# A change to a kernel

A Trainium2 kernel in raw Bass. Each change is traced through the code before it is run; then its result is given, and at the end why.

## The kernel

This version passes the check below. Parts that the changes do not touch are left out, as marked.

~~~python
import concourse.bass as bass
from concourse import mybir
from contextlib import ExitStack
F32 = mybir.dt.float32
BF16 = mybir.dt.bfloat16
ALU = mybir.AluOpType
ACT = mybir.ActivationFunctionType
AX = mybir.AxisListType
P = 128
C = 256
CK = C // P
CH = 512
TT = CH // P
HEADS, KVH, HD = 16, 4, 16
REP = HEADS // KVH
KW = KVH * HD
NE = 8
DI, DS, DTR = 512, 16, 16
DM = DI // P
TAPS = 4
HALO = TAPS - 1
WIN = CH + 2 * HALO
UNITS = DM * DS
class Phase:
# ... lines 25 to 28 left out
    def sb(self, name, shape, dtype=F32):
        return self.ctx.enter_context(self.nc.sbuf_tensor(f"{self.tag}_{name}", shape, dtype))
    def sem(self, name):
        self.sems.append(self.nc.alloc_semaphore(f"{self.tag}_{name}"))
        return self.sems[-1]
    def __exit__(self, *exc):
        if exc[0] is None:
# ... lines 36 to 39 left out
def looped(eng, n, body):
    if n > 1:
        with eng.Fori(0, n - 1) as i:
            body(i, False)
    body(n - 1, True)
def hold(eng, sem, value, passed):
    eng.wait_ge(sem, value)
    eng.sem_inc(passed, 1)
def rows(ap, i):
    return ap[bass.ds(i * CH, CH), :].rearrange("(t p) c -> p t c", p=P)
def cols(ap, i):
    return ap[:, bass.ds(i * CH, CH)].rearrange("(m p) t -> p m t", p=P)
def make_constants(nc, ident):
    with Phase(nc, "const") as ph:
        made = ph.sem("made")
        with nc.Block() as block:
            @block.gpsimd
            def _(pool):
                nc.gpsimd.memset(ident[:, :], 0.0).then_inc(made, 1)
                pool.wait_ge(made, 1)
                nc.gpsimd.affine_select(out=ident[:, :], in_=ident[:, :], compare_op=ALU.not_equal, fill=1.0,
                                        base=0, pattern=[[-1, P]], channel_multiplier=1).then_inc(made, 1)
                pool.wait_ge(made, 2)
def ffn_in(nc, tag, psum, ident, x, t_out, qp, kp, v_out, w_norm, wqT, wkT, wvT, B, S):
    NC = S // CH
    n_chunks = B * NC
    STORES = 16 * (TT + 3 * (CK + 1))
    with Phase(nc, tag) as ph:
        sb, sem = ph.sb, ph.sem
# ... lines 69 to 88 left out
        dve_passed, sp_passed = sem("dve_passed"), sem("sp_passed")
# ... lines 90 to 92 left out
        stored = sem("stored")
        with nc.Block() as block:
            @block.sync
            def _(sp):
# ... lines 97 to 101 left out
                def chunk(i, last):
                    if not last:
# ... lines 104 to 108 left out
                    b, token = i // NC, bass.ds((i % NC) * CH, CH)
                    for t in range(TT):
                        sp.dma_start(v_out[bass.ds(b * KVH, KVH), bass.ds((i % NC) * CH + t * P, P), :]
                                     .rearrange("g p d -> p g d"),
                                     vs[:, t, :].rearrange("p (g d) -> p g d", g=KVH)).then_inc(stored, 16)
                    for part, done in enumerate((high, mid, low)):
                        sp.wait_ge(done, 2 * (i + 1))
                        for m in range(CK):
                            heads = bass.ds(b * HEADS + m * (P // HD), P // HD)
                            sp.dma_start(qp[heads, part, :, token], q3[:, part, m, :]).then_inc(stored, 16)
                        sp.dma_start(kp[bass.ds(b * KVH, KVH), part, :, token], k3[:, part, :]).then_inc(stored, 16)
                looped(sp, n_chunks, chunk)
                sp.wait_ge(t_stored, 16 * n_chunks)
                sp.wait_ge(stored, STORES * n_chunks)
            @block.vector
            def _(dve):
                def norm(i):
# ... lines 126 to 128 left out
                    hold(dve, stats, 2 * TT * i + TT, dve_passed)
# ... lines 130 to 151 left out
                def split(i):
                    dve.wait_ge(q_ps, i + 1)
                    dve.wait_ge(high, 2 * i + 1)
                    nc.vector.tensor_tensor(qr[:, :, :], psum[:, 2:4, :], q3[:, 0, :, :], ALU.subtract).then_inc(rest, 1)
                    dve.wait_ge(high, 2 * i + 2)
                    nc.vector.tensor_tensor(kr[:, :], psum[0:KW, 4, :], k3[:, 0, :], ALU.subtract).then_inc(rest, 1)
                    dve.wait_ge(stored, STORES * i)
                    dve.wait_ge(mid, 2 * i + 1)
                    nc.vector.tensor_tensor(q3[:, 2, :, :], qr[:, :, :], q3[:, 1, :, :], ALU.subtract).then_inc(low, 1)
                    dve.wait_ge(mid, 2 * i + 2)
                    nc.vector.tensor_tensor(k3[:, 2, :], kr[:, :], k3[:, 1, :], ALU.subtract).then_inc(low, 1)
                norm(0)
                def chunk(i, last):
                    if not last:
                        norm(i + 1)
                    split(i)
                looped(dve, n_chunks, chunk)
            @block.tensor
            def _(pe):
                pe.wait_ge(w_in, 64)
                def chunk(i, last):
                    pe.wait_ge(aT_sb, CK * i)
                    for t in range(TT):
                        pe.wait_ge(a_ready, TT * i + t + 1)
                        for k in range(CK):
                            ins = nc.tensor.transpose(psum[:, k, t * P:(t + 1) * P], an[:, t, k * P:(k + 1) * P],
                                                      ident[:, :])
                    ins.then_inc(aT_ps, 1)
# ... lines 180 to 182 left out
                    for m in range(CK):
                        for k in range(CK):
                            ins = nc.tensor.matmul(psum[:, 2 + m, :], wq[:, k, m * P:(m + 1) * P], aT[:, k, :],
                                                   start=k == 0, stop=k == CK - 1)
                    ins.then_inc(q_ps, 1)
                    for k in range(CK):
                        ins = nc.tensor.matmul(psum[0:KW, 4, :], wk[:, k, :], aT[:, k, :],
                                               start=k == 0, stop=k == CK - 1)
                    ins.then_inc(k_ps, 1)
                    for t in range(TT):
                        for k in range(CK):
                            ins = nc.tensor.matmul(psum[:, 5, t * KW:(t + 1) * KW], aT[:, k, t * P:(t + 1) * P],
                                                   wv[:, k, :], start=k == 0, stop=k == CK - 1)
                    ins.then_inc(v_ps, 1)
                looped(pe, n_chunks, chunk)
            @block.scalar
            def _(act):
# ... lines 200 to 204 left out
                def chunk(i, last):
# ... lines 206 to 209 left out
                    if not last:
                        root(i + 1)
                    act.wait_ge(q_ps, i + 1)
                    act.wait_ge(stored, STORES * i)
                    nc.scalar.activation(q3[:, 0, :, :], psum[:, 2:4, :], ACT.Copy).then_inc(high, 1)
                    act.wait_ge(k_ps, i + 1)
                    nc.scalar.activation(k3[:, 0, :], psum[0:KW, 4, :], ACT.Copy).then_inc(high, 1)
                    act.wait_ge(v_ps, i + 1)
                    nc.scalar.activation(vs[:, :, :], psum[:, 5, 0:TT * KW].rearrange("p (t n) -> p t n", n=KW),
                                         ACT.Copy).then_inc(v_ready, 1)
                    act.wait_ge(rest, 2 * i + 1)
                    nc.scalar.activation(q3[:, 1, :, :], qr[:, :, :], ACT.Copy).then_inc(mid, 1)
                    act.wait_ge(rest, 2 * i + 2)
                    nc.scalar.activation(k3[:, 1, :], kr[:, :], ACT.Copy).then_inc(mid, 1)
                root(0)
                looped(act, n_chunks, chunk)
PARTS = 6 * HD
SROWS = PARTS + 3
VW = 32
NEG = -3.0e38
def attention(nc, tag, psum, ident, qp, kp, v_in, ao, B, S):
    NT_Q = S // P
# ... lines 232 to 296 stand in the diff
                        src = qp[bass.ds(it * REP, REP), 0:n, :, :]
                        sp.dma_start(q[row:row + n * HD, :, :], src.rearrange("h p d t -> (p d) h t")).then_inc(loaded[par], 16)
                        for r in range(n):
                            sp.dma_start(k[row + r * HD:row + (r + 1) * HD, :],
                                         kp[bass.ds(it, 1), 3 - n, :, :].rearrange("o d t -> (o d) t")).then_inc(loaded[par], 16)
                        row += n * HD
                    sp.dma_start(v[:, :, 0:HD], v_in[bass.ds(it, 1), :, :].rearrange("o (n p) d -> p (o n) d", p=P)
                                 ).then_inc(loaded[par], 16)
                def put_maxima(it, par):
# ... lines 306 to 335 stand in the diff
                            hold(pool, e_ready, E0 + 2 * (it * NB + s + 1), pool_passed)
                            part = E[:, s % PB, :, off:off + P]
                            nc.gpsimd.affine_select(out=part, in_=part, compare_op=ALU.is_ge, fill=0.0, base=0,
                                                    pattern=[[0, REP], [1, P]], channel_multiplier=-1).then_inc(masked, 1)
                phase_steps(pool, step)
# ... lines 341 to 413 stand in the diff
                        off = max(diag(s), 0) * P
                        def score(h):
                            if h % 2 == 0:
                                pe.wait_ge(e_ready, E0 + 2 * (it * NB + s) + h // 2 - 1)
                            ins = nc.tensor.matmul(psum[:, h, off:CH], k[:, kb * P:(kb + 1) * P],
# ... lines 419 to 447 stand in the diff
                    act.wait_ge(mT_ps, it + 1)
                    act.wait_ge(m_in, 48 * it)
                    nc.scalar.activation(m3[:, 0, :], psum[0:MROWS, turn_bank(("max", 0)), 0:P], ACT.Copy).then_inc(m_high, 1)
                def split_middle(it):
                    act.wait_ge(m_rest, it + 1)
                    nc.scalar.activation(m3[:, 1, :], mr[:, :], ACT.Copy).then_inc(m_mid, 1)
# ... lines 454 to 460 stand in the diff
                            act.wait_ge(s_ps, 2 * (it * NB + s) + hp + 1)
                            if hp == 0:
# ... lines 463 to 503 stand in the diff
                    dve.wait_ge(m_mid, it + 1)
                    nc.vector.tensor_tensor(m3[:, 2, :], mr[:, :], m3[:, 1, :], ALU.subtract).then_inc(m_low, 1)
                def normalise(it, qb):
                    dve.wait_ge(oT_ps, it * NQB + qb + 1)
                    o = psum[:, turn_bank(("out", qb)), :].rearrange("p (t h d) -> p t h d", t=TT, h=REP)
                    dve.wait_ge(normed, it * NQB + qb)
                    nc.vector.reciprocal(rec[:, :, :], o[:, :, :, HD]).then_inc(recip, 1)
                    dve.wait_ge(recip, it * NQB + qb + 2)
                    dve.wait_ge(stored, 16 * (it * NQB + qb))
                    nc.vector.tensor_tensor(on[:, :, :, :], o[:, :, :, 0:HD],
                                            rec[:, :, :].unsqueeze(3).to_broadcast([P, TT, REP, HD]), ALU.mult
                                            ).then_inc(normed, 1)
                dve.wait_ge(recip, 1)
                for s in range(NB):
# ... lines 518 to 535 stand in the diff
    ADDED0 = 6
    with Phase(nc, tag) as ph:
        sb, sem = ph.sb, ph.sem
        aos = sb("aos", [P, TT, C])
        ts = sb("ts", [P, TT, C])
        xs = [sb(f"xs{p}", [P, TT, C]) for p in range(2)]
        h = [sb(f"h{p}", [P, TT, C]) for p in range(2)]
        un = sb("un", [P, TT, C])
        aT = sb("aT", [P, CK, CH])
        uT = [sb(f"uT{p}", [P, CK, CH]) for p in range(2)]
        acc = sb("acc", [P, 2, C])
        res = sb("res", [P, TT, C])
        sq = sb("sq", [P, C])
        ss, va, ri, rs = (sb(n, [P, TT]) for n in ("ss", "va", "ri", "rs"))
        lg, ex, sel = (sb(n, [P, TT, NE]) for n in ("lg", "ex", "sel"))
        comb = [sb(f"comb{p}", [P, TT, NE]) for p in range(2)]
        gt, ge, gl, gu, above = (sb(n, [P, TT, NE, NE]) for n in ("gt", "ge", "gl", "gu", "above"))
# ... lines 553 to 560 left out
        w_in, ones, masks, sp_passed = sem("w_in"), sem("ones"), sem("masks"), sem("sp_passed")
# ... lines 562 to 566 left out
        e_ps, added, r_ready, stored = sem("e_ps"), sem("added"), sem("r_ready"), sem("stored")
        BANK_A, BANK_O, BANK_L, BANKS_E = 0, 2, 2, (4, 5, 6, 7)
        def phase_steps(eng, step):
            if n_chunks > 2:
                with eng.Fori(0, n_chunks // 2 - 1) as j:
# ... lines 572 to 575 left out
        with nc.Block() as block:
            @block.sync
            def _(sp):
                def load(i, par, first=False):
                    if not first:
                        hold(sp, aT_ps, i, sp_passed)
                        hold(sp, h_ready, 2 * i, sp_passed)
                    sp.dma_start(aos[:, :, :], rows(ao, i)).then_inc(at_in, 16)
                    sp.dma_start(ts[:, :, :], rows(t_in, i)).then_inc(at_in, 16)
                    if not first:
                        sp.wait_ge(r_ready, TT * (i - 1))
                    sp.dma_start(xs[par][:, :, :], rows(x, i)).then_inc(x_in[par], 16)
                load(0, 0, True)
# ... lines 589 to 593 left out
                def step(i, par, nxt):
                    if nxt:
                        load(i + 1, 1 - par)
                    sp.wait_ge(r_ready, TT * (i + 1))
                    sp.dma_start(rows(x_out, i), res[:, :, :]).then_inc(stored, 16)
                phase_steps(sp, step)
                sp.wait_ge(stored, 16 * n_chunks)
            @block.gpsimd
            def _(pool):
# ... lines 603 to 608 left out
            def _(pe):
                pe.wait_ge(w_in, 80)
                def project(i):
                    pe.wait_ge(at_in, 32 * (i + 1))
                    pe.wait_ge(uT_sb, CK * i)
                    for t in range(TT):
                        for k in range(CK):
                            ins = nc.tensor.transpose(psum[:, BANK_A + k, t * P:(t + 1) * P],
                                                      aos[:, t, k * P:(k + 1) * P], ident[:, :])
                    ins.then_inc(aT_ps, 1)
                    pe.wait_ge(aT_sb, CK * (i + 1))
                    pe.wait_ge(l_sb, i)
                    for t in range(TT):
                        o = psum[:, BANK_O + t // 2, (t % 2) * C:(t % 2 + 1) * C]
                        for k in range(CK):
                            ins = nc.tensor.matmul(o, aT[:, k, t * P:(t + 1) * P], wo[:, k, :],
                                                   start=k == 0, stop=k == CK - 1)
                        if t % 2:
                            ins.then_inc(o_ps, 1)
                def gate(i, par):
                    for t in range(TT):
                        pe.wait_ge(u_ready, TT * i + t + 1)
                        for k in range(CK):
                            ins = nc.tensor.transpose(psum[:, BANK_A + k, t * P:(t + 1) * P],
                                                      un[:, t, k * P:(k + 1) * P], ident[:, :])
                    ins.then_inc(uT_ps, 1)
                    pe.wait_ge(uT_sb, CK * (i + 1))
                    for t in range(TT):
                        for k in range(CK):
                            ins = nc.tensor.matmul(psum[:, BANK_L, t * NE:(t + 1) * NE], uT[par][:, k, t * P:(t + 1) * P],
                                                   wg[:, k, :], start=k == 0, stop=k == CK - 1)
                    ins.then_inc(l_ps, 1)
                def experts(i, par, tiles):
                    for t in tiles:
                        for e in range(NP):
                            n = t * NP + e
                            pe.wait_ge(added, ADDED0 + TT * NE * i + 2 * (n - 3))
                            for k in range(CK):
                                ins = nc.tensor.matmul(psum[:, BANKS_E[n % 4], :], uT[par][:, k, t * P:(t + 1) * P],
                                                       we[:, k, 2 * e:2 * e + 2, :], start=k == 0, stop=k == CK - 1)
                            ins.then_inc(e_ps, 1)
                project(0)
                gate(0, 0)
                def step(i, par, nxt):
                    if nxt:
                        project(i + 1)
                    experts(i, par, range(0, TT - 1))
                    if nxt:
                        gate(i + 1, 1 - par)
                    experts(i, par, range(TT - 1, TT))
                phase_steps(pe, step)
            @block.scalar
            def _(act):
                act.wait_ge(w_in, 80)
                def first(i, par):
# ... lines 664 to 677 left out
                    if not (isinstance(i, int) and i < 2):
                        act.wait_ge(e_ps, TT * NP * (i - 1))
# ... lines 680 to 684 left out
                first(0, 0)
                def step(i, par, nxt):
                    if nxt:
                        first(i + 1, 1 - par)
                phase_steps(act, step)
            @block.vector
            def _(dve):
# ... lines 692 to 694 left out
                def normalise(i, par):
                    for n in range(2):
                        dve.wait_ge(o_ps, 2 * i + n + 1)
                        dve.wait_ge(at_in, 32 * (i + 1))
                        nc.vector.tensor_tensor(h[par][:, 2 * n:2 * n + 2, :],
                                                psum[:, BANK_O + n, :].rearrange("p (t c) -> p t c", t=2),
# ... lines 701 to 709 left out
                def choose(i, par):
                    done = [0]
                    def did(ins):
                        ins.then_inc(gated, 1)
# ... lines 714 to 721 left out
                    did(nc.vector.reduce_max(best[:, :], lg[:, :, :], AX.X))
# ... lines 723 to 729 left out
                    did(nc.vector.reduce_sum(rank[:, :, :], above[:, :, :, :], AX.X))
# ... lines 731 to 733 left out
                    did(nc.vector.reduce_sum(den[:, :], lg[:, :, :], AX.X))
                    did(nc.vector.reciprocal(rden[:, :], den[:, :]))
                    if not (isinstance(i, int) and i < 2):
# ... lines 737 to 739 left out
                    assert done[0] == GATE
                def add_experts(i, par, tiles):
                    dve.wait_ge(comb_ready, i + 1)
                    for t in tiles:
                        for e in range(NE):
                            n = t * NE + e
                            if e % 2 == 0:
                                dve.wait_ge(e_ps, TT * NP * i + n // 2 + 1)
# ... lines 748 to 752 left out
                        if t == 0:
                            dve.wait_ge(x_in[par], 16 * (i // 2 + 1))
                            dve.wait_ge(stored, 16 * i)
# ... lines 756 to 758 left out
                normalise(0, 0)
                choose(0, 0)
                def step(i, par, nxt):
                    add_experts(i, par, range(0, 1))
                    if nxt:
                        normalise(i + 1, 1 - par)
                    add_experts(i, par, range(1, TT))
                    if nxt:
                        choose(i + 1, 1 - par)
                phase_steps(dve, step)
def mamba_in(nc, tag, psum, ident, x, base, xp, zs, w_norm, b_norm, inT, B, S):
    NC = S // CH
    n_chunks = B * NC
    with Phase(nc, tag) as ph:
        sb, sem = ph.sb, ph.sem
# ... lines 774 to 787 left out
        dve_passed, sp_passed = sem("dve_passed"), sem("sp_passed")
        s_ready, a_ready, b_ready, b_stored = sem("s_ready"), sem("a_ready"), sem("b_ready"), sem("b_stored")
        aT_ps, aT_sb, x_ps, z_ps = sem("aT_ps"), sem("aT_sb"), sem("x_ps"), sem("z_ps")
        x_ready, z_ready, stored, zeroed = sem("x_ready"), sem("z_ready"), sem("stored"), sem("zeroed")
        with nc.Block() as block:
            @block.sync
            def _(sp):
# ... lines 795 to 799 left out
                for b in range(B):
                    for at in (0, HALO + S):
                        sp.dma_start(xp[:, b, at:at + HALO].rearrange("(m p) t -> p m t", p=P), zero[:, :, :]).then_inc(zeroed, 16)
                def chunk(i, last):
# ... lines 804 to 809 left out
                    sp.dma_start(xp[:, bass.ds(i // NC, 1), bass.ds((i % NC) * CH + HALO, CH)]
                                 .rearrange("(m p) o t -> p m (o t)", p=P), xo[:, :, :]).then_inc(stored, 16)
                    hold(sp, z_ready, DM * (i + 1), sp_passed)
                    sp.dma_start(cols(zs, i), zo[:, :, :]).then_inc(stored, 16)
                looped(sp, n_chunks, chunk)
                sp.wait_ge(b_stored, 16 * n_chunks)
                sp.wait_ge(stored, 32 * n_chunks)
                sp.wait_ge(zeroed, 1 + 32 * B)
            @block.vector
            def _(dve):
# ... lines 820 to 858 left out
            def _(pe):
                pe.wait_ge(w_in, 48)
                def chunk(i, last):
                    pe.wait_ge(aT_sb, CK * i)
                    for t in range(TT):
                        pe.wait_ge(a_ready, TT * i + t + 1)
                        for k in range(CK):
                            ins = nc.tensor.transpose(psum[:, k, t * P:(t + 1) * P], an[:, t, k * P:(k + 1) * P],
# ... lines 867 to 869 left out
                    for m in range(DM):
                        for half, bank, read, made in ((0, 2, x_ready, x_ps), (1, 4, z_ready, z_ps)):
                            if not (isinstance(i, int) and i == 0 and m < 2):
                                pe.wait_ge(read, DM * i + m - 1)
                            at = half * DI + m * P
                            for k in range(CK):
                                ins = nc.tensor.matmul(psum[:, bank + m % 2, :], wi[:, k, at:at + P], aT[:, k, :],
# ... lines 877 to 885 left out
            def _(act):
# ... lines 887 to 905 left out
def mamba_scan(nc, tag, psum, ident, reverse, xp, zs, y_other, y_out, conv_w, conv_b, xprojT, dtT, dt_b, a_log, d_w, B, S):
    NC = S // CH
    N = B * NC
    BC = 2 * DS
# ... lines 910 to 912 left out
    BANK_A = 4
    bank = lambda n: 6 + n % 2
# ... lines 915 to 921 left out
    with Phase(nc, tag) as ph:
        sb, sem = ph.sb, ph.sem
# ... lines 924 to 946 left out
        sp_passed, dve_passed = sem("sp_passed"), sem("dve_passed")
        w_in, made, a_exp, a_neg = sem("w_in"), sem("made"), sem("a_exp"), sem("a_neg")
# ... lines 949 to 953 left out
        zeroed, y_read, stored = sem("zeroed"), sem("y_read"), sem("stored")
# ... lines 955 to 958 left out
        def in_steps(eng, step, start=None):
# ... lines 960 to 968 left out
                def load(i):
                    at = place(i)
                    sp.dma_start(win[:, :, :], xp[:, bass.ds(at // NC, 1), bass.ds((at % NC) * CH, WIN)]
                                 .rearrange("(m p) o t -> p m (o t)", p=P)).then_inc(win_in, 16)
                def store(i):
                    hold(sp, y_ready, DM * (i + 1), sp_passed)
                    sp.dma_start(cols(y_out, place(i)), yo[:, :, :]).then_inc(stored, 16)
# ... lines 976 to 981 left out
                def step(i, par, pending, put_off):
                    hold(sp, taps, DM * HALO * (i + 1), sp_passed)
                    load(i + 1)
                    if pending:
                        store(i - 1)
                    if reverse:
                        hold(sp, y_ready, DM * i, sp_passed)
                        sp.dma_start(zi[:, :, :], cols(zs, place(i))).then_inc(z_in, 16)
                        hold(sp, y_added, DM * (i + 1), sp_passed)
                        sp.dma_start(yi[:, :, :], cols(y_other, place(i + 1))).then_inc(y_in, 16)
                    if not put_off:
                        store(i)
# ... lines 994 to 1011 left out
                def step(i, par, pending, put_off):
                    for k, (n, m) in enumerate(UNIT):
                        pool.wait_ge(scanned, UNITS * i + k + 1)
                        if m == 0:
                            pool.wait_ge(c_sb, DS * i + n + 1)
                        pool.wait_ge(summed, SUM0 + UNITS * i + k - GB + 1)
                        nc.gpsimd.tensor_tensor(hc[:, k % GB, :], h[:, k % HB, :], cs[:, n % CB, :], ALU.mult).then_inc(hc_ready, 1)
                        if K_DU <= k < K_DU + 2 * DM and (k - K_DU) % 2 == 0:
                            times_u(i + 1, 1 - par, (k - K_DU) // 2)
# ... lines 1021 to 1113 left out
                    def split(at):
                        act.wait_ge(xp_ps, i + 1)
                        act.wait_ge(bc_rest, i)
                        nc.scalar.activation(xd[:, :], psum[0:BC + DTR, at, :], ACT.Copy).then_inc(xd_sb, 1)
                        act.wait_ge(xd_sb, i + 1)
                        nc.scalar.activation(bc[par][0:BC, :], xd[0:BC, :], ACT.Copy).then_inc(bc_high, 1)
# ... lines 1120 to 1205 left out
                    def split():
                        dve.wait_ge(bc_high, i + 1)
                        nc.vector.tensor_tensor(rest[:, :], xd[0:BC, :], bc[par][0:BC, :], ALU.subtract).then_inc(bc_rest, 1)
                        dve.wait_ge(bc_rest, i + 1)
                        nc.vector.tensor_copy(mid0[:, :], rest[:, :]).then_inc(made, 1)
# ... lines 1211 to 1277 left out
        sb, sem = ph.sb, ph.sem
# ... lines 1279 to 1282 left out
        w_in, loaded = sem("w_in"), [sem("loaded_even"), sem("loaded_odd")]
        o_ps, added, stored = sem("o_ps"), sem("added"), sem("stored")
# ... lines 1285 to 1291 left out
                def load(i, par, at):
                    sp.dma_start(ys[par][:, :, :], cols(y_in, at)).then_inc(loaded[par], 16)
                    sp.dma_start(bs[par][:, :, :], rows(base, at)).then_inc(loaded[par], 16)
# ... lines 1295 to 1297 left out
                def step(i, par):
                    sp.wait_ge(added, 2 * (i + 1))
                    sp.dma_start(rows(x_out, i), res[:, :, :]).then_inc(stored, 16)
                    load(i + 2, par, (i + 2) % n_chunks)
# ... lines 1302 to 1308 left out
                def step(i, par):
                    pe.wait_ge(loaded[par], 32 * (i // 2 + 1))
                    pe.wait_ge(added, 2 * i)
                    for t in range(TT):
                        for m in range(DM):
                            ins = nc.tensor.matmul(psum[:, 2 * par + t // 2, (t % 2) * C:(t % 2 + 1) * C],
                                                   ys[par][:, m, t * P:(t + 1) * P], wo[:, m, :], start=m == 0, stop=m == DM - 1)
                        if t % 2:
                            ins.then_inc(o_ps, 1)
# ... lines 1318 to 1320 left out
                def step(i, par):
                    dve.wait_ge(stored, 16 * i)
                    dve.wait_ge(loaded[par], 32 * (i // 2 + 1))
                    for n in range(2):
                        dve.wait_ge(o_ps, 2 * i + n + 1)
                        nc.vector.tensor_tensor(res[:, 2 * n:2 * n + 2, :],
                                                psum[:, 2 * par + n, :].rearrange("p (t c) -> p t c", t=2),
                                                bs[par][:, 2 * n:2 * n + 2, :], ALU.add).then_inc(added, 1)
                phase_steps(dve, step)
def macaron_block(nc, x, out, f, m, B, S):
    NT, N = B * S, B * S // CH
    scratch = lambda name, shape, dtype=F32: nc.dram_tensor(name, shape, dtype, kind="Internal").ap()
# ... lines 1333 to 1336 left out
    ao = scratch("ao", (NT, C))
# ... lines 1338 to 1342 left out
        psum = ctx.enter_context(nc.psum_tensor("psum", [P, 8, CH], F32))
# ... lines 1344 to 1356 left out
def kernel(**inputs):
# ... lines 1358 to 1361 left out
    B, S, _ = a["L0_attn_x"].shape
# ... lines 1363 to 1388 left out
~~~

## The check

Each version is built for the chip and then run in the instruction-level simulator with its race detector on. The run must end, and the outputs must be finite and agree with the reference within bounds. A version can fail by a data race, a semaphore race, a deadlock, NaN or inf, wrong values, a read of memory that it has not written, or a refusal by the build. The simulator fills memory that was never written with NaN and refuses most reads of bytes that still belong to an earlier tile.

## Change 1, to the kernel above

~~~diff
--- before.py
+++ after.py
@@ -232,65 +232,97 @@
     NQB = S // CH
     N = B * KVH
     MROWS = REP * NT_Q
+    NBUF = 3
+    assert N > 1 and (N - 1) % NBUF == 0
     blocks = [(qb, kb) for qb in range(NQB) for kb in range(TT * (qb + 1))]
-    pieces = [(i, h, c) for i in range(NT_Q) for h in range(REP) for c in range(0, i + 1, TT)]
-    NB, NP = len(blocks), len(pieces)
-    M_START, M_END = NB // 8, NB - max(2, NB // 10)
-    M_TURN = M_END + 1
-    before = [NP * (min(max(s, M_START), M_END) - M_START) // (M_END - M_START) for s in range(NB + 1)]
-    share = [pieces[before[s]:before[s + 1]] for s in range(NB)]
+    NB = len(blocks)
+    pieces = []
+    for i in range(NT_Q):
+        for c in range(0, i + 1, TT):
+            w = min(TT, i + 1 - c) * P
+            per = CH // w
+            pieces += [(i, c, w, range(h, h + per)) for h in range(0, REP, per)]
+    NP = len(pieces)
     PB = 4
     LAG = 2
     E0, PV0 = 1, PB - 1
+    def diag(s):
+        qb, kb = blocks[s]
+        return kb - TT * qb
     def closes(s):
         return s >= 0 and blocks[s][1] == TT * (blocks[s][0] + 1) - 1
+    M_END = NB - 5 if NB >= 10 else 1
+    M_TURN = M_END
+    M_MID = M_TURN + 1
+    span = [CH - max(diag(s), 0) * P + 64 for s in range(NB)]
+    cost = [w * len(heads) + 90 for _, _, w, heads in pieces]
+    before = [0]
+    for s in range(NB):
+        due = sum(cost) * sum(span[:s + 1]) / sum(span[:M_END])
+        n = before[-1]
+        while n < NP and sum(cost[:n + 1]) <= due + 1:
+            n += 1
+        before.append(n)
+    assert before[M_END] == NP
+    share = [pieces[before[s]:before[s + 1]] for s in range(NB)]
     uses = []
     for s in range(NB):
         uses += [("piece", n) for n in range(before[s], before[s + 1])]
-        uses += [("out", blocks[s - LAG - 1][0])] * closes(s - LAG - 1) + [("max", 0)] * (s == M_TURN)
-    uses += [("out", NQB - 1)]
+        back = s - LAG - 1
+        if back >= 0 and closes(back):
+            uses += [("out", blocks[back][0])]
+        elif back < 0 and closes(NB + back):
+            uses += [("out", NQB - 1)]
+        uses += [("max", 0)] * (s == M_TURN)
+    uses += [("gap", 0)] * (-len(uses) % 3)
     place = {use: n for n, use in enumerate(uses)}
     turn_bank = lambda use: 5 + place[use] % 3
-    last_use = lambda use: uses[place[use] - 3] if place[use] >= 3 else None
-    def last_piece(n):
-        return max((j for j in range(n) if turn_bank(("piece", j)) == turn_bank(("piece", n))), default=-1)
-    def diag(s):
-        qb, kb = blocks[s]
-        return kb - TT * qb
+    def out_of(it, qb):
+        return it - 1 if qb == NQB - 1 else it
+    def used_before(it, use):
+        n = place[use] - 3
+        for _ in range(len(uses)):
+            at, kind = (it, uses[n]) if n >= 0 else (it - 1, uses[n + len(uses)])
+            early = isinstance(it, int) and ((kind[0] == "out" and out_of(at, kind[1]) < 0) or at < -1 or (at == -1 and kind[0] == "out"))
+            if kind[0] != "gap" and not early:
+                return at, kind
+            n -= 3
+            if n < -len(uses):
+                return None
+        return None
     with Phase(nc, tag) as ph:
         sb, sem = ph.sb, ph.sem
-        Q = [sb(f"q{p}", [SROWS, REP, S], BF16) for p in range(2)]
-        K = [sb(f"k{p}", [SROWS, S], BF16) for p in range(2)]
-        V = [sb(f"v{p}", [P, S // P, VW]) for p in range(2)]
+        Q = [sb(f"q{p}", [SROWS, REP, S], BF16) for p in range(NBUF)]
+        K = [sb(f"k{p}", [SROWS, S], BF16) for p in range(NBUF)]
+        V = [sb(f"v{p}", [P, S // P, VW]) for p in range(NBUF)]
         E = sb("e", [P, PB, REP, CH])
         O = sb("o", [P, CH])
         on = sb("on", [P, TT, REP, HD])
         rec = sb("rec", [P, TT, REP])
         mask = sb("mask", [P, P], BF16)
         identb = sb("identb", [P, P], BF16)
-        mx = sb("mx", [P, MROWS, NQB])
+        mx = sb("mx", [P, REP, NT_Q, NQB])
         nm = sb("nm", [P, MROWS])
         m3 = sb("m3", [MROWS, 3, P], BF16)
         mr = sb("mr", [MROWS, P])
-        made, loaded = sem("made"), [sem("loaded_even"), sem("loaded_odd")]
+        made, loaded = sem("made"), [sem(f"loaded{p}") for p in range(NBUF)]
         m_ps, m_red, n_max, mT_ps = sem("m_ps"), sem("m_red"), sem("n_max"), sem("mT_ps")
         m_high, m_rest, m_mid, m_low, m_in = sem("m_high"), sem("m_rest"), sem("m_mid"), sem("m_low"), sem("m_in")
         sp_passed, pool_passed, pe_passed = sem("sp_passed"), sem("pool_passed"), sem("pe_passed")
         s_ps, e_ready, masked, pv = sem("s_ps"), sem("e_ready"), sem("masked"), sem("pv")
         o_sb, oT_ps, recip, normed, stored = sem("o_sb"), sem("oT_ps"), sem("recip"), sem("normed"), sem("stored")
         BANK_O = 4
+        LOADS = 160
+        N_MADE = 3 * NBUF + 2
         def phase_steps(eng, step):
-            if N > 2:
-                with eng.Fori(0, N // 2 - 1) as j:
-                    step(j * 2, 0, True, True)
-                    step(j * 2 + 1, 1, True, True)
-            step(N - 2, 0, True, False)
-            step(N - 1, 1, False, False)
+            step(0, 0, True)
+            with eng.Fori(0, (N - 1) // NBUF) as j:
+                for r in range(1, NBUF + 1):
+                    step(j * NBUF + r, r % NBUF, False)
         with nc.Block() as block:
             @block.sync
             def _(sp):
                 def load(it, par):
-                    b, g = it // KVH, it % KVH
                     q, k, v = Q[par], K[par], V[par]
                     row = 0
                     for n in (3, 2, 1):
@@ -306,30 +338,36 @@
                     for p_ in range(3):
                         sp.wait_ge((m_high, m_mid, m_low)[p_], it + 1)
                         sp.dma_start(Q[par][PARTS + p_:PARTS + p_ + 1, :, :], m3[:, p_, :]).then_inc(m_in, 16)
-                sp.wait_ge(made, 9)
-                load(0, 0)
-                load(1, 1)
+                def store(it, qb):
+                    b, g = it // KVH, it % KVH
+                    sp.wait_ge(normed, it * NQB + qb + 1)
+                    sp.dma_start(ao[bass.ds(b * S + qb * CH, CH), bass.ds(g * REP * HD, REP * HD)]
+                                 .rearrange("(t p) c -> p t c", p=P),
+                                 on[:, :, :, :].rearrange("p t h d -> p t (h d)")).then_inc(stored, 16)
+                sp.wait_ge(made, N_MADE + 1)
+                for it in range(NBUF - 1):
+                    load(it, it)
                 put_maxima(0, 0)
-                def step(it, par, nxt, ld):
-                    b, g = it // KVH, it % KVH
-                    for qb in range(NQB):
-                        if nxt and qb == NQB - 1:
-                            put_maxima(it + 1, 1 - par)
-                        sp.wait_ge(normed, it * NQB + qb + 1)
-                        sp.dma_start(ao[bass.ds(b * S + qb * CH, CH), bass.ds(g * REP * HD, REP * HD)]
-                                     .rearrange("(t p) c -> p t c", p=P),
-                                     on[:, :, :, :].rearrange("p t h d -> p t (h d)")).then_inc(stored, 16)
-                    if ld:
-                        hold(sp, pv, PV0 + (it + 1) * NB, sp_passed)
-                        load(it + 2, par)
+                def step(it, par, first):
+                    if not first:
+                        store(it - 1, NQB - 1)
+                        hold(sp, pv, PV0 + it * NB, sp_passed)
+                    load((it + 2) % N, (par + 2) % NBUF)
+                    for qb in range(NQB - 1):
+                        store(it, qb)
+                    put_maxima(it + 1, (par + 1) % NBUF)
                 phase_steps(sp, step)
+                store(N - 1, NQB - 1)
                 sp.wait_ge(stored, 16 * NQB * N)
+                sp.wait_ge(m_in, 48 * (N + 1))
+                for p in range(NBUF):
+                    sp.wait_ge(loaded[p], LOADS * len(range(p, N + 2, NBUF)))
             @block.gpsimd
             def _(pool):
-                pool.wait_ge(made, 8)
+                pool.wait_ge(made, N_MADE)
                 nc.gpsimd.affine_select(out=mask[:, :], in_=mask[:, :], compare_op=ALU.is_ge, fill=NEG, base=0,
                                         pattern=[[-1, P]], channel_multiplier=1).then_inc(made, 1)
-                def step(it, par, nxt, ld):
+                def step(it, par, first):
                     for s in range(NB):
                         if diag(s) >= 0:
                             off = diag(s) * P
@@ -341,73 +379,70 @@
             @block.tensor
             def _(pe):
                 pe.sem_inc(pv, PV0)
-                pe.wait_ge(made, 9)
+                pe.wait_ge(made, N_MADE + 1)
                 def bank_is_free(it, use):
-                    kind, n = last_use(use) or ("none", 0)
+                    found = used_before(it, use)
+                    if found is None:
+                        return
+                    at, (kind, n) = found
                     if kind == "piece":
-                        pe.wait_ge(m_red, (it + 1) * NP + n + 1)
+                        pe.wait_ge(m_red, (at + 1) * NP + n + 1)
                     elif kind == "out":
-                        pe.wait_ge(normed, it * NQB + n + 1)
+                        pe.wait_ge(normed, out_of(at, n) * NQB + n + 1)
                     elif kind == "max":
-                        pe.wait_ge(m_high, it + 2)
-                        pe.wait_ge(m_rest, it + 2)
-                    elif kind == "none":
-                        pe.wait_ge(m_red, (it + 1) * NP)
-                        pe.wait_ge(m_rest, it + 1)
-                        pe.wait_ge(normed, it * NQB)
+                        pe.wait_ge(m_high, at + 2)
+                        pe.wait_ge(m_rest, at + 2)
                 def maxima(it, par, first, todo, beside=True):
                     q, k = Q[par], K[par]
                     if first == 0 and todo:
-                        pe.wait_ge(loaded[par], 160 * (it // 2 + 1))
-                    for n, (i, h, c) in enumerate(todo, first):
-                        if not beside:
-                            if last_piece(n) >= 0:
-                                pe.wait_ge(m_red, last_piece(n) + 1)
+                        pe.wait_ge(loaded[par], LOADS * (it // NBUF + 1))
+                    for n, (i, c, w, heads) in enumerate(todo, first):
+                        turn = turn_bank(("piece", n))
+                        if beside:
+                            bank_is_free(it - 1, ("piece", n))
                         else:
-                            bank_is_free(it - 1, ("piece", n))
-                        w = min(TT, i + 1 - c) * P
-                        bank = psum[:, turn_bank(("piece", n)), :]
-                        is_diag = c + TT > i
-                        ins = nc.tensor.matmul(bank[:, 0:w], q[0:PARTS, h, i * P:(i + 1) * P], k[0:PARTS, c * P:c * P + w],
-                                               start=True, stop=not is_diag)
-                        if is_diag:
-                            ins = nc.tensor.matmul(bank[:, w - P:w], identb[:, :], mask[:, :], start=False, stop=True)
+                            same = [j for j in range(n) if turn_bank(("piece", j)) == turn]
+                            if same:
+                                pe.wait_ge(m_red, same[-1] + 1)
+                        for j, h in enumerate(heads):
+                            at = psum[:, turn, j * w:(j + 1) * w]
+                            is_diag = c + TT > i
+                            ins = nc.tensor.matmul(at, q[0:PARTS, h, i * P:(i + 1) * P], k[0:PARTS, c * P:c * P + w],
+                                                   start=True, stop=not is_diag)
+                            if is_diag:
+                                ins = nc.tensor.matmul(psum[:, turn, (j + 1) * w - P:(j + 1) * w], identb[:, :], mask[:, :],
+                                                       start=False, stop=True)
                         ins.then_inc(m_ps, 1)
                 def turn_maxima(it):
                     hold(pe, n_max, it + 1, pe_passed)
                     nc.tensor.transpose(psum[0:MROWS, turn_bank(("max", 0)), 0:P], nm[:, :], ident[:, :]).then_inc(mT_ps, 1)
-                def weighted(it, par, s, half):
+                def weighted(it, par, s):
                     qb, kb = blocks[s]
                     off = max(diag(s), 0) * P
-                    lo, hi = max(off, half * CH // 2), (half + 1) * CH // 2
-                    if half == 0:
-                        pe.wait_ge(e_ready, E0 + 2 * (it * NB + s + 1))
-                        if diag(s) >= 0:
-                            n_diag = sum(diag(z) >= 0 for z in range(s + 1))
-                            pe.wait_ge(masked, it * NQB * TT + n_diag)
-                        if kb == 0:
-                            pe.wait_ge(o_sb, it * NQB + qb)
-                    if lo < hi:
-                        for h in range(REP):
-                            ins = nc.tensor.matmul(psum[32 * h:32 * h + VW, BANK_O, lo:hi], V[par][:, kb, :],
-                                                   E[:, s % PB, h, lo:hi], start=kb == 0 and half == 0, stop=closes(s) and half == 1,
-                                                   tile_position=(0, 32 * h))
-                        if half:
-                            ins.then_inc(pv, 1)
-                def turn_output(it, qb, nxt):
+                    pe.wait_ge(e_ready, E0 + 2 * (it * NB + s + 1))
+                    if diag(s) >= 0:
+                        n_diag = sum(diag(z) >= 0 for z in range(s + 1))
+                        pe.wait_ge(masked, it * NQB * TT + n_diag)
+                    if kb == 0:
+                        pe.wait_ge(o_sb, it * NQB + qb)
+                    for h in range(REP):
+                        ins = nc.tensor.matmul(psum[32 * h:32 * h + VW, BANK_O, off:CH], V[par][:, kb, :],
+                                               E[:, s % PB, h, off:CH], start=kb == 0, stop=closes(s),
+                                               tile_position=(0, 32 * h))
+                    ins.then_inc(pv, 1)
+                def turn_output(it, qb, at):
                     pe.wait_ge(o_sb, it * NQB + qb + 1)
-                    if nxt:
-                        bank_is_free(it, ("out", qb))
-                    else:
-                        pe.wait_ge(normed, it * NQB + qb)
+                    bank_is_free(at, ("out", qb))
                     for t in range(TT):
                         ins = nc.tensor.transpose(psum[:, turn_bank(("out", qb)), t * P:(t + 1) * P], O[:, t * P:(t + 1) * P], ident[:, :])
                     ins.then_inc(oT_ps, 1)
                 for s in range(NB):
                     maxima(0, 0, before[s], share[s], beside=False)
                 turn_maxima(0)
-                def step(it, par, nxt, ld):
+                def step(it, par, first):
                     q, k = Q[par], K[par]
+                    nxt = (par + 1) % NBUF
+                    last = (par + 2) % NBUF
                     pe.wait_ge(m_in, 48 * (it + 1))
                     for s in range(NB):
                         qb, kb = blocks[s]
@@ -419,29 +454,35 @@
                                                    q[:, h, qb * CH + off:(qb + 1) * CH], start=True, stop=True)
                             if h % 2:
                                 ins.then_inc(s_ps, 1)
-                        made_m, n_m, span = 0, len(share[s]) if nxt else 0, 2 * REP
-                        def maxima_up_to(at):
-                            upto = min(n_m, -(-at * n_m // span))
-                            maxima(it + 1, 1 - par, before[s] + made_m, share[s][made_m:upto])
-                            return max(upto, made_m)
-                        for h in range(REP):
-                            made_m = maxima_up_to(h + 1 if h == 0 else h)
-                            score(h)
-                        for half in range(2):
-                            made_m = maxima_up_to(REP + 2 * half)
-                            if s >= LAG:
-                                weighted(it, par, s - LAG, half)
-                        made_m = maxima_up_to(span)
-                        if closes(s - LAG - 1):
-                            turn_output(it, blocks[s - LAG - 1][0], nxt)
-                        if nxt and s == M_TURN:
+                        cut = [before[s] + len(share[s]) * n // 4 for n in range(5)]
+                        def some_maxima(n):
+                            maxima(it + 1, nxt, cut[n], pieces[cut[n]:cut[n + 1]])
+                        score(0)
+                        score(1)
+                        some_maxima(0)
+                        score(2)
+                        score(3)
+                        some_maxima(1)
+                        some_maxima(2)
+                        if s >= LAG:
+                            weighted(it, par, s - LAG)
+                        elif not first:
+                            weighted(it - 1, last, NB + s - LAG)
+                        some_maxima(3)
+                        back = s - LAG - 1
+                        if back >= 0 and closes(back):
+                            turn_output(it, blocks[back][0], it)
+                        elif back < 0 and closes(NB + back) and not first:
+                            turn_output(it - 1, NQB - 1, it)
+                        if s == M_TURN:
                             bank_is_free(it, ("max", 0))
                             turn_maxima(it + 1)
-                    for s in range(NB - LAG, NB):
-                        weighted(it, par, s, 0)
-                        weighted(it, par, s, 1)
-                    turn_output(it, NQB - 1, nxt)
                 phase_steps(pe, step)
+                for s in range(NB - LAG, NB):
+                    weighted(N - 1, (N - 1) % NBUF, s)
+                pe.wait_ge(m_red, (N + 1) * NP)
+                pe.wait_ge(m_rest, N + 1)
+                turn_output(N - 1, NQB - 1, N)
             @block.scalar
             def _(act):
                 def split_high(it):
@@ -454,7 +495,7 @@
                 act.sem_inc(e_ready, E0)
                 split_high(0)
                 split_middle(0)
-                def step(it, par, nxt, ld):
+                def step(it, par, first):
                     for s in range(NB):
                         off = max(diag(s), 0) * P
                         for hp in range(2):
@@ -463,41 +504,45 @@
                                 act.wait_ge(pv, PV0 + it * NB + s - PB + 1)
                             nc.scalar.activation(E[:, s % PB, 2 * hp:2 * hp + 2, off:CH], psum[:, 2 * hp:2 * hp + 2, off:CH],
                                                  ACT.Exp, scale=HD ** -0.5).then_inc(e_ready, 1)
-                        if closes(s - LAG):
+                        if s >= LAG and closes(s - LAG):
                             output(it, s - LAG)
-                        if nxt and s == M_TURN:
+                        elif s < LAG and closes(NB + s - LAG) and not first:
+                            output(it - 1, NB + s - LAG)
+                        if s == M_TURN:
                             split_high(it + 1)
+                        if s == M_MID:
                             split_middle(it + 1)
-                    output(it, NB - 1)
                 def output(it, s):
                     qb = blocks[s][0]
                     act.wait_ge(pv, PV0 + it * NB + s + 1)
                     act.wait_ge(oT_ps, it * NQB + qb)
                     nc.scalar.activation(O[:, :], psum[:, BANK_O, :], ACT.Copy).then_inc(o_sb, 1)
                 phase_steps(act, step)
+                output(N - 1, NB - 1)
             @block.vector
             def _(dve):
-                for p in range(2):
+                for p in range(NBUF):
                     nc.vector.memset(V[p][:, :, HD:VW], 0.0).then_inc(made, 1)
                     nc.vector.memset(K[p][PARTS:SROWS, :], 1.0).then_inc(made, 1)
-                dve.wait_ge(made, 4)
-                for p in range(2):
+                dve.wait_ge(made, 2 * NBUF)
+                for p in range(NBUF):
                     nc.vector.memset(V[p][:, :, HD:HD + 1], 1.0).then_inc(made, 1)
                 nc.vector.memset(mask[:, :], 0.0).then_inc(made, 1)
                 nc.vector.tensor_copy(identb[:, :], ident[:, :]).then_inc(made, 1)
-                nc.vector.memset(mx[:, :, :], NEG).then_inc(recip, 1)
+                nc.vector.memset(mx[:, :, :, :], NEG).then_inc(recip, 1)
                 def reduce(it, first, todo):
-                    for n, (i, h, c) in enumerate(todo, first):
+                    for n, (i, c, w, heads) in enumerate(todo, first):
                         dve.wait_ge(m_ps, it * NP + n + 1)
                         if n == 0:
                             dve.wait_ge(n_max, it)
-                        w = min(TT, i + 1 - c) * P
-                        nc.vector.reduce_max(mx[:, h * NT_Q + i, c // TT:c // TT + 1], psum[:, turn_bank(("piece", n)), 0:w],
+                        nc.vector.reduce_max(mx[:, heads[0]:heads[-1] + 1, i, c // TT],
+                                             psum[:, turn_bank(("piece", n)), 0:len(heads) * w].rearrange("p (h w) -> p h w", w=w),
                                              AX.X).then_inc(m_red, 1)
                 def negate(it):
                     dve.wait_ge(m_red, (it + 1) * NP)
                     dve.wait_ge(mT_ps, it)
-                    nc.vector.tensor_reduce(nm[:, :], mx[:, :, :], AX.X, ALU.max, negate=True).then_inc(n_max, 1)
+                    nc.vector.tensor_reduce(nm[:, :], mx[:, :, :, :].rearrange("p h i c -> p (h i) c"), AX.X, ALU.max,
+                                            negate=True).then_inc(n_max, 1)
                 def split(it):
                     dve.wait_ge(m_high, it + 1)
                     nc.vector.tensor_tensor(mr[:, :], psum[0:MROWS, turn_bank(("max", 0)), 0:P], m3[:, 0, :], ALU.subtract).then_inc(m_rest, 1)
@@ -518,18 +563,20 @@
                     reduce(0, before[s], share[s])
                 negate(0)
                 split(0)
-                def step(it, par, nxt, ld):
+                def step(it, par, first):
                     for s in range(NB):
-                        if nxt:
-                            reduce(it + 1, before[s], share[s])
-                        if closes(s - LAG - 1):
-                            normalise(it, blocks[s - LAG - 1][0])
-                        if nxt and s == M_END - 1:
+                        reduce(it + 1, before[s], share[s])
+                        back = s - LAG - 1
+                        if back >= 0 and closes(back):
+                            normalise(it, blocks[back][0])
+                        elif back < 0 and closes(NB + back) and not first:
+                            normalise(it - 1, NQB - 1)
+                        if s == M_END - 1:
                             negate(it + 1)
-                    if nxt:
-                        split(it + 1)
-                    normalise(it, NQB - 1)
+                        if s == M_MID:
+                            split(it + 1)
                 phase_steps(dve, step)
+                normalise(N - 1, NQB - 1)
 def ffn_out(nc, tag, psum, ident, ao, t_in, x, x_out, w_norm, woT, gateT, expT, n_chunks):
     NP = NE // 2
     GATE = 13
~~~

### Trace

1. The diff in order.
 - Set-up: `NBUF = 3`, an assert on `N`; `pieces` now pack several heads per bank; new `M_END`, `M_TURN`, `M_MID`, `share`; `uses` is padded to a multiple of 3; `used_before` replaces `last_use`. Banks 5–7 are affected.
 - Buffers: Q, K, V in three copies, `mx` as `[P, REP, NT_Q, NQB]`, three `loaded` semaphores; `phase_steps` is step 0 followed by a loop of three steps.
 - Sync: `store` split off, `load((it + 2) % N, ...)`, new final waits.
 - GpSimd: only the `made` count and the step signature.
 - Tensor: packed maxima, `weighted` without halves, the last two blocks of an item carried into the next step, an epilogue.
 - Scalar and Vector: the last output and `normalise` are carried over, the split moves to `M_MID`, epilogues follow.

2. Loop range. `step(0, 0, True)` runs, then `Fori(0, (N - 1) // NBUF)` with steps `j*3 + 1 .. j*3 + 3`. `looped` pairs `Fori(0, n - 1)` with `body(n - 1, ...)`, so the end is exclusive. For N = 4 the items are 0; 1, 2, 3, with par 0; 1, 2, 0. Every item runs once. B is set in omitted lines, so whether the assert holds cannot be read here; N = 4 and N = 16 satisfy it.

3. `made`. Vector makes 2 memsets per buffer (6), 3 single-column memsets, the mask and `identb`: 11 = `3 * NBUF + 2`. GpSimd adds one. The waits for 11 and 12 fit.

4. Loads. One load is a q transfer plus n k transfers for n = 3, 2, 1 (9), plus v: 10 × 16 = 160 = `LOADS`. Step `it` loads item it+2 into buffer (it+2)%3, last used by item it-1. Can that overwrite live data? `hold(sp, pv, PV0 + it * NB, sp_passed)` requires every weighted block of it-1; the Trainium skill's TensorE page says matmuls start and complete in program order, so that item's score reads are finished as well. For N = 4, buffer 1 holds items 1 and 4, and `maxima(4, 1)` waits for 160 × (4//3 + 1) = 320, which is two loads. The final waits count items 0..N+1, exactly the loads issued.

5. Packed pieces. For w = 128, 256, 384, 512, `per` is 4, 2, 1, 1, so at most 512 columns are used. Does a later head's `start=True` spoil an earlier head? The PSUM page of the Trainium skill says that such a start clears the bank's bits but not its data. Each head's mask matmul follows its own score matmul before the next head begins, so no accumulation is left open. `reduce_max` reads `[P, h, w]` and writes `[P, h]`; its shapes agree. The `(h i)` view keeps the old row order of `nm`.

6. `weighted`. A block with `kb == 0` has off = 0 (for qb = 0, diag is 0; otherwise it is negative), so its start covers all 512 columns. Later blocks accumulate on `off:CH`. The four heads lie in separate quadrants. `pv` still rises once per block.

7. Carry-over. At s = 1 of step it, `weighted(it - 1, last, NB - 1)` is issued, and Scalar's `output(it - 1, NB - 1)` follows its exps for s = 1. At s = 2, `weighted(it, par, 0)` waits `o_sb >= it*NQB`, which that output supplies. NB is a multiple of 4, so E slots keep their numbering across items. No cycle appears here.

8. Bank history in step 0. `("out", NQB - 1)` is not issued there, and `early` skips it. In the first looped step, can a register `it` = 1 refer to that missing out? With NB = 4 it can: piece 0 goes back to place 12, and its `normed` wait is for 0. The older occupant, piece 9, was reduced before negate, the split and `m_in`, and PE has waited `m_in >= 48 * (it + 1)`. That line orders it.

9. The PE epilogue. After `weighted(N - 1, ...)` come `pe.wait_ge(m_red, (N + 1) * NP)`, `pe.wait_ge(m_rest, N + 1)` and `turn_output(N - 1, NQB - 1, N)`. The call reaches `bank_is_free(N, ("out", NQB - 1))`. What does it wait for?
 - The final out is placed at s = 2, after the pieces of s = 0, 1, 2.
 - S = 512: NB = 4, M_END = 1, all 11 pieces at places 0–10, max at 11, out at 12. `n = 12 - 3 = 9` gives `("piece", 9)`.
 - S = 1024: NP = 38, M_END = 7; spans to s = 2 total 1344 of 3264, so roughly 15 pieces precede the out, and three places back is again a piece.
 - S = 2048: about 140 pieces over 35 blocks put around ten before it, with the same kind of result.
 - Since `n >= 0`, `used_before` takes `(it, uses[n])`, so at = N. `early` is False: the kind is not "out" and N is not below -1. It returns `(N, ("piece", n))`.
 - The wait becomes `pe.wait_ge(m_red, (N + 1) * NP + n + 1)`.

10. Can `m_red` reach that? Its increments are in `reduce`: NP for item 0 in the preamble, and NP in each of the N steps through `reduce(it + 1, ...)`. The total is (N + 1) × NP. With N = 4, NP = 11 that is 55, while the wait asks for 5 × 11 + 10 = 65. There is no step N, so no piece of item N+1 is computed or reduced. The explicit wait for `(N + 1) * NP` just before passes at 55; the following one never does.

11. Consequence. PE stops before the last transposes, `oT_ps` stays at N × NQB - 1, Vector's `normalise(N - 1, NQB - 1)` waits for N × NQB, and Sync's `store(N - 1, NQB - 1)` waits for `normed`. The removed branch `else: pe.wait_ge(normed, it * NQB + qb)` was what served the final item before.

12. Remaining places. `negate` and `split` keep their waits, `nm` is guarded by `mT_ps`, and the Scalar epilogue waits for `pv` of the last block, which PE issues before stopping. SBUF growth is one extra Q, K and V, modest beside 208 KiB.

13. Weighing. The unreachable `m_red` wait is met on every schedule for each size tried. No earlier race or bad value was found on the printed lines. The one rival is the assert on N, which depends on an unseen batch size. The forecast is a deadlock at the end of the attention phase.

Verdict before the run: it deadlocks (chance of passing: 4 in 100).

### Result

The version deadlocked.

~~~text
DeadlockException: Deadlock detected!
simulate(): machine quiescent with 13 timeline(s) still parked — deadlock:
  The program has branches, so an instruction said to be still to come may never run.
  Core 0: PE is stuck at I-7016 (Matmult, kernel.py:437): ffn1_att_m_red (Sem105) is 2380 and must be >= 2389. Everything found on this core that adds to it has run; DVE I-11380 (TensorReduce, kernel.py:538) is the last in program order.
  Core 0: PL is stuck at I-11414 (EventSemaphore, just before kernel.py:36): barrier_Pool_Activation_PE_DVE_SP_gather (Sem96) is 1 and must be >= 4. SP I-11411 (Drain) would add 1, but comes 4 instructions after I-943, where SP is stuck; 70 more instructions would add to it.
  Core 0: ACT is stuck at I-11406 (EventSemaphore, just after kernel.py:519): barrier_Pool_Activation_PE_DVE_SP_release (Sem97) is 0 and must be >= 1. PL I-11415 (EventSemaphore, just before kernel.py:36) would add 4, but comes 1 instruction after I-11414, where PL is stuck; 17 more instructions would add to it.
  Core 0: DVE is stuck at I-11395 (EventSemaphore, just before kernel.py:555): ffn1_att_oT_ps (Sem121
~~~

## Trying a fix

Steps 9 and 10 found it: PE's 2380 is `(N + 1) * NP` = 17 × 140, and 2389 is that plus `n + 1` with n = 8. The final call needs a wait on finished work: `normed` for the previous output, beside the two explicit waits.

~~~diff
--- before.py
+++ after.py
@@ -433,5 +433,8 @@
                 def turn_output(it, qb, at):
                     pe.wait_ge(o_sb, it * NQB + qb + 1)
-                    bank_is_free(at, ("out", qb))
+                    if at is None:
+                        pe.wait_ge(normed, it * NQB + qb)
+                    else:
+                        bank_is_free(at, ("out", qb))
                     for t in range(TT):
                         ins = nc.tensor.transpose(psum[:, turn_bank(("out", qb)), t * P:(t + 1) * P], O[:, t * P:(t + 1) * P], ident[:, :])
@@ -483,5 +486,5 @@
                 pe.wait_ge(m_red, (N + 1) * NP)
                 pe.wait_ge(m_rest, N + 1)
-                turn_output(N - 1, NQB - 1, N)
+                turn_output(N - 1, NQB - 1, None)
             @block.scalar
             def _(act):
~~~

Item N's reductions and its split are covered by `m_red` and `m_rest`. The new wait asks `normed` for N × NQB - 1, which Vector reaches before its epilogue, so every earlier reader of the turn banks has finished. No cycle or space is added. The remaining risk is a fault in the last output, store or closing waits, or in a later phase, that the deadlock hid; the recount of their totals found none. Chance of passing: 90 in 100.

The patched version passed the check.

The run confirms that PE, Vector and Sync finish the phase, and the later phases pass at the size checked; the patched version was not run on a chip. The patch cures the fault and keeps the whole change. The added wait demands little that was not already awaited: for S = 2048, Vector issues the last earlier `normalise` at s = 26, before its final reductions, which `m_red` already awaits. The `normed` hunk was not tested alone. No printed place repeats the slip.

## Why change 1 failed

The deciding rule comes from the code: a wait above the sum of all increments cannot end. Before the change, the `nxt` argument protected these lines: on the final item it was False, so `turn_output` never looked up work of a further item. A chip would hang too, since the Trainium skill's page on hangs names unsatisfiable semaphore waits as a usual cause (not run).

The trace in hindsight. The forecast was right. Steps 9 and 10 decided it, and they hold. Step 10's worked case, 55 against 65, recounts correctly for N = 4, NP = 11 (not run). Step 9's "around ten before it" is 11 for S = 2048, consistent with piece 8. Step 2 has one slip: it says that B is set in omitted lines, but `B, S, _ = a["L0_attn_x"].shape` is printed, and only the input's shape is not. The sum in step 12 was not formed. The runs settle both doubts for their own size: the assert held, and the program built. The patched version's pass bears out, for that size, that no second fault was hidden behind the deadlock.

To carry over. When the last iteration of a pipelined loop is moved into an epilogue that reuses a helper with the index N, evaluate each wait the helper emits and compare it with the total of all increments. A lookup of the previous user of a bank may name work that only a further iteration would do.
